# A change to a kernel

A Trainium2 kernel in raw Bass. Each change is traced through the code before it is run; then its result is given, and at the end why.

## The inputs

From the reference program:

~~~python
kernel_name = 'mk_early_fusion_d1_tok_img2048_r4_60660c'
~~~

The reference program's inputs, by name, type and shape:

~~~text
x: float32 [8, 192, 64, 2]
txt: float32 [8, 128, 512]
L0_tok_log_dt: float32 [192]
L0_tok_B_ri: float32 [192, 64, 2]
L0_tok_inv_A_real: float32 [192, 64]
L0_tok_A_imag: float32 [192, 64]
L0_attn_Wq: float32 [512, 512]
L0_attn_Wk: float32 [128, 512]
L0_attn_Wv: float32 [128, 512]
L0_attn_Wo: float32 [512, 512]
L0_attn_bo: float32 [512]
L0_ffn_w_gate: float32 [2048, 512]
L0_ffn_w_up: float32 [2048, 512]
L0_ffn_w_down: float32 [512, 2048]
~~~

## The kernel

This version passes the check below. Parts that the changes do not touch are left out, as marked.

~~~python
import math
from contextlib import ExitStack
import concourse.bass as bass
from concourse import mybir
F32 = mybir.dt.float32
BF16 = mybir.dt.bfloat16
I32 = mybir.dt.int32
ACT = mybir.ActivationFunctionType
ALU = mybir.AluOpType
AX = mybir.AxisListType
NB = 8
NH = 192
NS = 64
L = 512
TXT = 128
SEQ = NH + TXT
# ... lines 17 to 21 left out
        self.eng, self.sem, self.n, self.base = eng, sem, 0, 0
# ... lines 23 to 37 left out
def identities(nc, P):
    m = Mem(nc)
    with m.ctx:
        s = m.sem("id_step")
        with nc.Block() as block:
            @block.gpsimd
            def _(pool):
# ... lines 45 to 49 left out
                nc.gpsimd.tensor_copy(P["identb"][:], P["ident"][:]).then_inc(s, 1)
# ... lines 51 to 59 left out
def ssm_phase(nc, I, P):
# ... lines 61 to 66 left out
    with m.ctx:
# ... lines 68 to 120 left out
        S = lambda i: sm[:, i, :]
# ... lines 122 to 129 left out
        with nc.Block() as block:
# ... lines 131 to 169 left out
            def _(dve):
# ... lines 171 to 194 left out
                link(ts(S(R1), S(WC), ROUND, ROUND, ALU.add, ALU.subtract))
                link(tt(S(F1), S(WC), S(R1), ALU.subtract))
                link(ts(S(T1), S(WC), 0.5, None, ALU.mult))
                link(ts(S(R1), S(T1), ROUND, ROUND, ALU.add, ALU.subtract))
                link(tt(S(FH), S(T1), S(R1), ALU.subtract))
                link(ts(S(T2), S(F1), 0.25, None, ALU.add))
                link(ts(S(R1), S(T2), ROUND, ROUND, ALU.add, ALU.subtract))
# ... lines 202 to 204 left out
                link(ts(tb[:, 0], t3[:], ROUND, ROUND, ALU.add, ALU.subtract))
                tt(t3[:], t3[:], tb[:, 0], ALU.subtract).then_inc(s_d2a, 1)
                dve.wait_ge(s_a2d, 3)
                link(ts(S(T1), S(EX), 1.0, None, ALU.add))
# ... lines 209 to 211 left out
                link(nc.vector.scalar_tensor_tensor(S(ER), S(T2), -2.0, S(T1), ALU.mult, ALU.add))
# ... lines 213 to 215 left out
                link(tt(S(T1), S(T1), S(T2), ALU.add))
# ... lines 217 to 223 left out
                link(tt(S(T1), S(T1), S(T2), ALU.add))
# ... lines 225 to 231 left out
                link(tt(S(T1), S(T1), S(T2), ALU.add))
# ... lines 233 to 244 left out
                link(tt(GA, GA, g2, ALU.add))
# ... lines 246 to 278 left out
            def _(act):
# ... lines 280 to 282 left out
                for j in range(2):
                    act.wait_ge(s_tp, j + 1)
                    nc.scalar.copy(prm[:, 2 * j:2 * j + 2, :], PS[j][:, 0:2 * NH].rearrange("p (q h) -> p q h", q=2)).then_inc(s_prm, 1)
# ... lines 286 to 319 left out
                A(tb[:, 0, 1:3], t3[:, 1:3], ACT.Sin, scale=-TURN, bias=P["cst"][:, 2:3]).then_inc(s_a2d, 1)
                A(tb[0:64, 0, 0], t3[0:64, 0], ACT.Sin, scale=-TURN, bias=P["cst"][0:64, 2:3])
                A(tb[64:128, 1, 0], t3[64:128, 0], ACT.Sin, scale=-TURN, bias=P["cst"][64:128, 2:3]).then_inc(s_a2d, 1)
# ... lines 323 to 326 left out
                def copy_kernel(k, u):
                    act.wait_ge(s_k, k * 2 + u + 3)
                    nc.scalar.copy(KC[:, bass.ds(k * 2 * KSTEP + u * KSTEP, KSTEP), :],
# ... lines 330 to 337 left out
                for q in range(1, 16, 2):
                    act.wait_ge(s_tr, q + 1)
                    nc.scalar.copy(H0.rearrange("p t (a b) -> p b t a", a=NA)[:, 4 * q:4 * q + 4],
# ... lines 341 to 391 left out
class Count:
    def __init__(self, m, name, n):
        self.sem, self.n = m.sem(name), n
    def this(self, b, k=None):
        return (b + 1) * self.n + (self.n if k is None else k)
    def last(self, b, k=None):
        return b * self.n + (self.n if k is None else k)
def attention_phase(nc, I, P, h0d, xhd, D_, h1d, out):
# ... lines 400 to 411 left out
    with m.ctx:
# ... lines 413 to 437 left out
        ST = [m.ps(f"ST{i}", [128, 2, 512]) for i in range(2)]
        R = m.ps("R", [128, 2, 512])
        OA = m.ps("OA", [128, 512])
        PJ = m.ps("PJ", [128, 512])
        MT = OA[0:NT, 384:512]
        H0, TX, st = P["H0"], P["TX"], P["st"]
        NTI, HID, HALF = NB * SEQ // 128, 2048, 1024
        wst = [carve(HALF) for _ in range(2)]
        wqb = [carve(HALF // 2).bitcast(BF16) for _ in range(2)]
        bias = carve(L)
        hqT = [t.bitcast(BF16).rearrange("p (k t) -> p k t", k=16) for t in wst]
        DOWN = 16
        ROUNDS = {(6, 0, 1): 16, (6, 1, 1): 17, (6, 3, 1): 18, (7, 0, 1): 19, (7, 1, 7): 20, (7, 1, 8): 21, (7, 2, 7): 22, (7, 2, 8): 23}
        QUANTS = {(6, 0, 5): 16, (6, 1, 5): 17, (7, 0, 7): 18, (7, 0, 9): 19, (7, 2, 0): 20, (7, 2, 2): 21, (7, 3, 0): 22, (7, 3, 2): 23}
        LOADS = {(5, 1): (16,), (5, 2): (17,), (6, 2): (18,), (6, 3): (19,), (7, 1): (20, 21), (7, 2): (22, 23)}
        TURNS = {(5, 0): (15,), (7, 0): (16, 17), (7, 1): (18, 19), (7, 2): (20, 21), (7, 3): (22, 23)}
        dT = [qp[:].rearrange("p n s t -> p (n s t)")[:, 0:8 * L].rearrange("p (k f) -> p k f", k=8),
              xw[:, 0:4 * L].bitcast(BF16).rearrange("p (k f) -> p k f", k=8)]
        p0 = pr[0].rearrange("p k j t -> p (k j t)")
        p1 = pr[1][:].rearrange("p k j t -> p (k j t)")
        ha, hf, hc, sg, oo = [[p0[:, (2 * k + i) * L:(2 * k + i + 1) * L] for i in range(2)] for k in range(5)]
        xq = [p0[:, 10 * L + L // 2 * i:10 * L + L // 2 * (i + 1)].bitcast(BF16) for i in range(2)]
        xqT = [p0[:, 11 * L + L // 2 * i:11 * L + L // 2 * (i + 1)].bitcast(BF16).rearrange("p (c t) -> p c t", c=4) for i in range(2)]
        hid = [p1[:, HID * i:HID * (i + 1)] for i in range(2)]
        hq = [p1[:, 2 * HID + HALF * i:2 * HID + HALF * (i + 1)].bitcast(BF16) for i in range(2)]
        stt = [m.sb(f"stt{i}", [128, 6]) for i in range(2)]
# ... lines 464 to 470 stand in the diff
        rs = m.sb("rs", [128, 24])
        nb = m.sb("nb", [128, 24])
        mh = m.sb("mh", [128, 24])
        ones = m.sb("ones", [128, 128])
        tot = m.sb("tot", [128, 3])
        rsg, nbg = [t[:].rearrange("p (g c) -> p g c", c=NB) for t in (rs, nb)]
        mvg = mv[:].rearrange("p (g c) v -> p g c v", c=NB)
        GROUPS = (lambda t: t[:, :, 0], lambda t: t[:, 0, 1:], lambda t: t[:, 1:, 1:])
        s_bn = m.sem("moments_chain")
        s_var = m.sem("variances_ready")
        s_mh = m.sem("exponents_set")
        s_ve = m.sem("variances_offset")
        s_rs = m.sem("rstd_ready")
        s_nb = m.sem("offsets_ready")
        s_nr = m.sem("rows_normalised")
        s_ho = m.sem("sum_rows_stored")
        s_x1 = m.sem("second_batch_and_text_stored")
        s_xo = m.sem("norm_rows_stored")
        s_tot = m.sem("totals_ready")
        s_pm = m.sem("totals_on_all")
        s_ws = m.sem("scales_ready")
        s_inv = m.sem("inverse_scales")
        C = lambda name, n: Count(m, name, n)
        each = lambda name, n, k=NP: [C(f"{name}{i}", n) for i in range(k)]
        c_x, c_r, c_rm = C("x_loaded", 48), C("residual_loaded", 32), C("tail_residual_loaded", 16)
        c_xp, c_xT = C("x_transposed", 4), C("x_copied", 4)
        c_pj = C("projected", 5)
        c_q1, c_r1, c_q2, c_q3 = C("part1", 5), C("rest1", 5), C("part2", 5), C("part3", 5)
        c_vp, c_v = C("values_projected", 1), C("values_copied", 1)
        c_qd = each("parts_stored", 16, NP + 1)
        c_kl, c_ql = C("key_stack_loaded", 48), each("query_stack_loaded", 16 * TERMS)
        c_m, c_mr = C("scores_rows", NT * NP), C("maxima", NT * NP)
        c_mt, c_nm, c_sh = C("maxima_transposed", NP), C("shifts_split", 2 * NP), each("shifts_loaded", 32)
        c_s, c_e = C("scores", 10 * NP), C("exps", 10 * NP)
        c_av, c_oe = C("values_weighted", 8), C("outputs_copied", 8)
        c_os, c_ol, c_ul = each("outputs_stored", 32, 2), each("outputs_loaded", 32, 2), each("sums_loaded", 32, 2)
        c_rc = C("sums_inverted", NP)
        c_an = C("attention_normalised", NP)
        c_wo, c_h1, c_hs = C("out_projected", 2), C("h1_ready", 2), C("h1_stored", 32)
        c_wm, c_hm, c_hsm = C("tails_projected", 1), C("tails_ready", 1), C("tails_stored", 16)
        counts = ([c_x, c_r, c_xp, c_xT, c_pj, c_q1, c_r1, c_q2, c_q3, c_vp, c_v, c_kl, c_m, c_mr, c_mt, c_nm, c_s, c_e, c_av,
                          c_oe, c_rc, c_an, c_wo, c_h1, c_hs, c_rm, c_wm, c_hm, c_hsm] + c_qd + c_ql + c_sh + c_os + c_ol + c_ul)
        s_bo = m.sem("bias_loaded")
        s_wl = [m.sem(f"weights_half_loaded{i}") for i in range(2)]
        s_wr = m.sem("weights_rounded_plus")
        s_wc = m.sem("weights_clipped_above")
        s_wq = m.sem("weights_quantised")
        s_wt = [m.sem("weights_turned0"), m.sem("weights_turned1")]
        ca = [C("norm_rows_loaded0", 16), C("norm_rows_loaded1", 16)]
        cf = [C("sum_rows_loaded0", 16), C("sum_rows_loaded1", 16)]
        co = [C("out_stored0", 16), C("out_stored1", 16)]
        c_ch, c_ag, c_ve, c_rs, c_ce = C("norm_chain", 7), C("moments", 1), C("var_eps", 1), C("rstd", 1), C("centred", 1)
        c_ab, c_fb = C("norm_rows_biased", 1), C("sum_rows_biased", 1)
        c_xq, c_xt, c_xe = C("tile_quantised", 1), C("tile_transposed", 1), C("tile_copied", 1)
# ... lines 525 to 534 stand in the diff
                    tile(i * 2 + 2 + u, i + 1, u, lambda d: True)
            for t in range(NTI - 2, NTI + 2):
                tile(t, t // 2, t % 2, lambda d: 0 <= t + d < NTI)
        def first(tile, t, *between):
            tile(t, t // 2, t % 2, lambda d: 0 <= t + d < NTI, *between)
        def wait(eng, c, value):
            eng.wait_ge(c.sem, value)
        def batches(eng, step):
            step(0, 0, lambda d: 0 <= d < NB, 0)
            with eng.Fori(0, (NB - 4) // 2) as i:
                for u in range(2):
                    step(i * 2 + 1 + u, 1 - u, lambda d: True, None)
            for b in range(NB - 3, NB):
                step(b, b % 2, lambda d: 0 <= b + d < NB, b)
        def wait_moved(eng, c, b, p, before=0):
            wait(eng, c[p % 2], c[p % 2].this(b, 16 * (p // 2 + 1 - before)))
        def group(b, par, p, d):
            k = (p + d) // NP
            return b + k, (par + k) % 2, (p + d) % NP, k
        with nc.Block() as block:
            @block.sync
            def _(sp):
                def load_x(b):
                    bb = bass.ds(b, 1)
                    wait(sp, c_xp, c_xp.last(b))
                    for part, t0, tn in ((0, 0, 128), (1, NH, 128), (2, 128, TAIL)):
                        sp.dma_start(xb[0:tn, part, :], xhd[bb, t0:t0 + tn, :].rearrange("o p l -> (o p) l")).then_inc(c_x.sem, 16)
                def load_residual(b, par):
                    bb = bass.ds(b, 1)
                    wait(sp, c_hs, c_hs.last(b))
                    sp.dma_start(ho[:, 0, :], h0d[bb, 0:128, :].rearrange("o p l -> (o p) l")).then_inc(c_r.sem, 16)
                    sp.dma_start(ho[:, 1, :], I["txt"][bb, :, :].rearrange("o p l -> (o p) l")).then_inc(c_r.sem, 16)
                    if par == 0:
                        wait(sp, c_hsm, c_hsm.last(b))
# ... lines 569 to 573 left out
                def store_h1(b):
                    for k in range(2):
                        wait(sp, c_h1, c_h1.this(b, k + 1))
                        sp.dma_start(h1d[bass.ds(b * SEQ + NH * k, 128), :], ho[:, k, :]).then_inc(c_hs.sem, 16)
                def store_parts(b, n):
                    wait(sp, c_q3, c_q3.this(b, n + 1))
                    if n == 0:
                        wait(sp, c_kl, c_kl.last(b))
                    else:
                        wait(sp, c_ql[n - 1], c_ql[n - 1].last(b))
                    sp.dma_start(D_["parts"][n].rearrange("s x t -> x s t"), qp[:, n, :, :]).then_inc(c_qd[n].sem, 16)
                def load_queries(b, p):
                    wait(sp, c_s, c_s.last(b, 10 * p + 10))
# ... lines 587 to 591 left out
                def load_keys(b, par):
                    wait(sp, c_s, c_s.last(b, 0))
# ... lines 594 to 597 left out
                def load_shifts(b, p):
                    wait(sp, c_nm, c_nm.this(b, 2 * p + 2))
                    for n, part in enumerate((n1, n2)):
                        if n:
                            wait(sp, c_an, c_an.last(b, p + 1))
# ... lines 603 to 608 left out
                def load_outputs(b, par, p, last):
                    if last:
                        wait(sp, c_an, c_an.this(b, p - 1))
                    wait_moved(sp, c_os, b, p)
                    src = D_["outs"][p].rearrange("g (j r) t -> g j r t", j=GRP)
                    sp.dma_start(sn[p % 2], src[:, :, D:2 * D, :]).then_inc(c_ul[p % 2].sem, 16)
                    sp.dma_start(aT[par][:, p, :], src[:, :, 0:D, :]).then_inc(c_ol[p % 2].sem, 16)
                def half_at(n):
                    if n < DOWN:
                        return n // 4 % 2, n // 8 * 2 + n % 4 // 2, n % 2
                    return 2, (n - DOWN) // 2, n % 2
                def load_half(n):
                    if n >= 2:
                        sp.wait_ge(s_wq, n - 1)
                    k, r, h = half_at(n)
                    if n < DOWN:
                        src = I["w_up" if k else "w_gate"][512 * r + 256 * h:512 * r + 256 * h + 256, :].rearrange("(i p) f -> p i f", p=128)
                        sp.dma_start(wst[h].rearrange("p (i f) -> p i f", i=2), src).then_inc(s_wl[h], 16)
                    else:
                        sp.dma_start(wst[h], I["w_down"][128 * r:128 * r + 128, HALF * h:HALF * h + HALF]).then_inc(s_wl[h], 16)
                def turn_half(n):
                    k, r, h = half_at(n)
                    sp.wait_ge(s_wq, n + 1)
                    if n == DOWN:
                        wait(sp, c_pj, c_pj.this(NB - 1))
                    dst = P["uT" if k else "gT"][:, r, 8 * h:8 * h + 8, :] if n < DOWN else dT[h][:, :, 128 * r:128 * r + 128]
                    sp.dma_start(dst, wqb[h], transpose=True).then_inc(s_wt[h], 16)
                def load_rows(t, par):
                    sp.dma_start(ha[par], h1d[bass.ds(t * 128, 128), :]).then_inc(ca[par].sem, 16)
                def tile(t, half, par, has):
# ... lines 639 to 644 stand in the diff
                        sp.dma_start(hf[par], h1d[bass.ds(t * 128, 128), :]).then_inc(cf[par].sem, 16)
                    if has(-2):
                        sp.dma_start(out[bass.ds((t - 2) * 128, 128), :], oo[par]).then_inc(co[par].sem, 16)
                def step(b, par, has):
                    last = not has(1)
                    for p in range(NP):
                        if last and p == 0:
                            sp.dma_start(bias, I["bo"].partition_broadcast(128)).then_inc(s_bo, 16)
                        b3, par3, p3, k3 = group(b, par, p, 3)
                        b1, par1, p1, k1 = group(b, par, p, 1)
                        bo, paro, po, ko = group(b, par, p, -2)
                        if has(ko):
                            load_outputs(bo, paro, po, not has(k1))
                        if has(k1):
                            load_shifts(b1, p1)
                        if has(k3):
                            load_queries(b3, p3)
                        for n in TURNS.get((b, p), (4 * b + p - 5,) if 1 <= b <= 4 and b + p > 1 else ()):
                            turn_half(n)
                        for n in LOADS.get((b, p), (4 * b + p - 3,) if 3 <= 4 * b + p < 19 else ()):
                            load_half(n)
                        if p and has(1):
                            store_parts(b + 1, p + 1)
                        if p == 0 and has(1):
                            store_parts(b + 1, 0)
                        if has(-1 if p == 0 else 0):
                            store_outputs(*((b - 1, 3) if p == 0 else (b, p - 1)))
                        if last and p == 3:
# ... lines 673 to 691 left out
                    sp.dma_start(h0d[:, 96 * k:96 * k + 96, :].rearrange("c p l -> p c l"), H0[:, 8 * k:8 * k + 8, :]).then_inc(s_ho, 16)
                for c in counts:
                    sp.sem_inc(c.sem, c.n)
                store_parts(0, 0)
                store_parts(0, 1)
                load_keys(0, 0)
                load_queries(0, 0)
                store_parts(0, 2)
                load_queries(0, 1)
                store_parts(0, 3)
                sp.wait_ge(s_x1, 32)
                load_x(1)
                load_queries(0, 2)
                load_shifts(0, 0)
                store_parts(0, 4)
                for q in s_wt:
                    sp.sem_inc(q, 16)
                for b in range(NB):
                    step(b, b % 2, lambda d: 0 <= b + d < NB)
                load_outputs(NB - 1, 1, 2, True)
                store_outputs(NB - 1, 3)
                load_residual(NB - 1, 1)
                load_outputs(NB - 1, 1, 3, True)
                first(tile, 0)
                first(tile, 1)
                store_tails(NB - 1)
# ... lines 718 to 724 stand in the diff
            def _(pe):
                mm = nc.tensor.matmul
                def rows(b, par, p, i):
                    if i == 0:
                        wait(pe, c_ql[p], c_ql[p].this(b))
                        if p == 0:
                            wait(pe, c_kl, c_kl.this(b))
                    for k in range(2):
                        t = 2 * i + k
                        wait(pe, c_mr, c_mr.this(b, NT * p + t - 1))
                        mm(R[:, k, 0:SEQ], qsf[p][0:KR, 128 * t:128 * t + 128], ks[par][0:KR, 2 * p + t // 10, :], start=True, stop=True).then_inc(c_m.sem, 1)
                def transpose_maxima(b, p):
                    wait(pe, c_mr, c_mr.this(b, NT * p + NT))
                    wait(pe, c_oe, c_oe.this(b, 2 * p - 4))
                    nc.tensor.transpose(MT, mx[p % 2][:], P["ident"][:]).then_inc(c_mt.sem, 1)
                def scores(b, par, p, unit):
                    kind, u = unit // 2, unit % 2
                    n = 10 * p + unit
                    if unit == 0:
                        wait(pe, c_sh[p], c_sh[p].this(b))
                    wait(pe, c_e, c_e.this(b, n - 1))
                    for h in range(2):
                        for gp in ((kind // 2,) if kind < 4 else (0, 1)):
                            g = 2 * p + gp
                            c0, cn = CH[kind % 2] if kind < 4 else CH[2]
                            o = ST[n % 2][:, h, 0:SEQ] if kind < 4 else ST[n % 2][64 * gp:64 * gp + 64, h, 0:SEQ]
                            ins = mm(o, ks[par][:, g, c0:c0 + cn], qs[p][:, GRP * gp + 2 * u + h, :], start=True, stop=True)
                    ins.then_inc(c_s.sem, 1)
                def weighted(b, par, p, gp, ch, behind_shifts):
# ... lines 754 to 762 left out
                    for j in range(GRP):
                        if ch < 2:
                            mm(OA[32 * j:32 * j + 32, 0:SEQ], vt[par][:, ch, g, :], pr[p % 2][:, 2 * gp + ch, j, :], start=(ch == 0), stop=False)
                        else:
                            ins = mm(OA[32 * j:32 * j + 32, 0:SEQ], vt[par][64 * gp:64 * gp + 64, 2, g, :],
# ... lines 768 to 770 left out
                def transpose_x(b, c, has_before):
                    if c == 0:
                        wait(pe, c_x, c_x.this(b))
                        if has_before:
                            wait(pe, c_h1, c_h1.this(b - 3))
# ... lines 776 to 788 left out
                def project(b, n, c, par=0, has_before=False):
                    if c == 0:
# ... lines 791 to 796 left out
                        if n == 4 and has_before:
                            if par:
                                wait(pe, c_h1, c_h1.this(b - 2, 1))
# ... lines 800 to 812 left out
                def project_out(b, par, k, c, has_after):
# ... lines 814 to 817 left out
                    if c == 0:
# ... lines 819 to 822 left out
                        else:
                            wait(pe, c_h1, c_h1.this(b, 1))
# ... lines 825 to 906 left out
                                elif unit == 6:
                                    O(1, 2), O(1, 3)
                                elif unit == 8:
                                    O(2, 0), O(2, 1)
                                elif unit == 9:
                                    O(2, 2), O(2, 3)
                pe.wait_ge(s_tot, 1)
                mm(OA[:, 0:3], ones[:], tot[:], start=True, stop=True).then_inc(s_pm, 1)
                for c in range(4):
                    transpose_first(c)
                for n in range(3):
                    for c in range(4):
                        project(0, n, c)
                for i in range(3):
                    values(0, i)
                for p in range(2):
                    for unit in range(10):
                        rows(0, 0, p, unit)
                        if p == 1 and unit == 0:
                            transpose_maxima(0, 0)
                        if unit < 4:
                            project(0, 3 + p, unit)
                batches(pe, step)
                def gate_up(t, par, n):
                    wait(pe, c_mu, c_mu.this(t, n - 1) if n >= 2 else c_mu.last(t, n + 3))
                    for ps, w in ((PG, "gT"), (PU, "uT")):
# ... lines 933 to 947 stand in the diff
                        ins = mm(PD[:], hqT[par][:, 8 * h + k, :], dT[h][:, k, :], start=(h == 0 and k == 0), stop=(h == 1 and k == 7))
                    if h == 1:
                        ins.then_inc(c_dn.sem, 1)
                def transpose_rows(t, par):
                    wait(pe, c_xq, c_xq.this(t))
                    wait(pe, c_xe, c_xe.this(t - 1))
                    for c in range(4):
                        ins = nc.tensor.transpose(PX[:, c, :], xq[par][:, 128 * c:128 * c + 128], P["identb"][:])
                    ins.then_inc(c_xt.sem, 1)
# ... lines 957 to 983 stand in the diff
                for gp in range(2):
                    for ch in range(3):
                        weighted(NB - 1, 1, 3, gp, ch, False)
                for q in s_wt:
                    pe.wait_ge(q, 16 + 16 * 8)
                first(tile, -1)
                first(tile, 0)
                first(tile, 1, project_tile)
                tiles(pe, tile)
            @block.scalar
            def _(act):
                def copy_x(b, c, first=False):
                    wait(act, c_xp, c_xp.this(b, c + 1))
                    if first:
                        nc.scalar.copy(xT[:, c, 0:128], PJ[:, 0:128])
                        nc.scalar.copy(xT[:, c, 128:HEAD], PJ[:, NH:SEQ])
                        tail = PJ[:, 128:NH]
                    else:
                        nc.scalar.copy(xT[:, c, 0:HEAD], PJ[:, 0:HEAD])
                        tail = PJ[:, HEAD:SEQ]
                    nc.scalar.copy(xT[:, c, HEAD:].rearrange("p (k t) -> p k t", k=2),
                                   tail.unsqueeze(1).to_broadcast([128, 2, TAIL])).then_inc(c_xT.sem, 1)
                def part1(b, n):
                    wait(act, c_qd[n], c_qd[n].last(b))
                    wait(act, c_pj, c_pj.this(b, n + 1))
                    nc.scalar.copy(qp[:, n, 0, :], PJ[:, 0:SEQ]).then_inc(c_q1.sem, 1)
                def part2(b, n):
                    wait(act, c_r1, c_r1.this(b, n + 1))
                    nc.scalar.copy(qp[:, n, 1, :], rr[:]).then_inc(c_q2.sem, 1)
                def values(b, par):
                    wait(act, c_vp, c_vp.this(b))
                    nc.scalar.copy(vt[par][:, :, :, 0:16], PJ[:, 0:384].rearrange("p (s g d) -> p s g d", s=3, g=KVH)).then_inc(c_v.sem, 1)
                def copy_outputs(b, p, gp):
                    if gp == 0:
                        wait_moved(act, c_os, b, p, 1)
                    wait(act, c_av, c_av.this(b, 2 * p + gp + 1))
                    nc.scalar.copy(os_[p % 2][:, gp, :], OA[:, 0:SEQ]).then_inc(c_oe.sem, 1)
                def step(b, par, has, known):
                    for p in range(NP):
# ... lines 1023 to 1027 left out
                        for unit in range(10):
                            n = 10 * p + unit
                            if has(0):
                                if unit == 0:
                                    wait(act, c_av, c_av.last(b, 6 + 2 * p) if p < 2 else c_av.this(b, 2 * (p - 1)))
# ... lines 1033 to 1073 left out
                def round_half(n, h, w):
                    act.wait_ge(s_wl[h], 16 * ((n - h) // 2 + 1) if w == 2 else n * 8 + 16 - 8 * h)
                    nc.scalar.activation(wst[h], wst[h], ACT.Identity, scale=P["inv"][:, w:w + 1], bias=P["cst"][:, 0:1]).then_inc(s_wr, 1)
                def normalise_text(c):
                    nc.scalar.activation(TX[:, c, :], TX[:, c, :], ACT.Identity, scale=rs[:, c:c + 1], bias=nb[:, c:c + 1]).then_inc(s_nr, 1)
                def normalise_rows(c):
                    for k in range(2):
                        n = NB * (k + 1) + c
                        nc.scalar.activation(H0[:, NB * k + c, :], H0[:, NB * k + c, :], ACT.Identity,
                                             scale=rs[0:96, n:n + 1], bias=nb[0:96, n:n + 1]).then_inc(s_nr, 1)
# ... lines 1084 to 1086 left out
                for v in vt:
                    nc.scalar.activation(v[:, :, :, 16:32], P["ident"][:, 0:1].unsqueeze(2).unsqueeze(3).to_broadcast([128, 3, KVH, 16]),
                                         ACT.Copy, scale=0.0, bias=1.0)
# ... lines 1090 to 1098 left out
                    normalise_text(c)
                part1(0, 2)
                part2(0, 2)
                values(0, 0)
                for c in range(4, NB):
                    normalise_text(c)
                act.wait_ge(s_nr, 7)
                act.dma_start(xhd[1:, NH:, :].rearrange("c p l -> p c l"), TX[:, 1:, :]).then_inc(s_x1, 16)
                act.wait_ge(s_nb, 2)
                act.wait_ge(s_ho, 32)
                normalise_rows(1)
                normalise_rows(2)
                part1(0, 3)
                part2(0, 3)
                normalise_rows(3)
                normalise_rows(4)
                normalise_rows(5)
                part1(0, 4)
                part2(0, 4)
                normalise_rows(6)
                normalise_rows(7)
                act.wait_ge(s_inv, 1)
                act.wait_ge(s_x1, 32)
                act.wait_ge(s_xo, 16 * (NB - 2))
                batches(act, step)
                for gp in range(2):
# ... lines 1125 to 1131 stand in the diff
                            wait(act, c_ih, c_ih.this(t))
# ... lines 1133 to 1154 stand in the diff
                tiles(act, tile)
            @block.gpsimd
            def _(pool):
                tt = nc.gpsimd.tensor_tensor
                def part3(b, n):
                    wait(pool, c_q2, c_q2.this(b, n + 1))
                    tt(qp[:, n, 2, :], rr[:], qp[:, n, 1, :], ALU.subtract).then_inc(c_q3.sem, 1)
                def normalise(b, par, p):
                    wait_moved(pool, c_ol, b, p)
                    wait(pool, c_rc, c_rc.this(b, p + 1))
                    if par == 0 and p == 0:
                        wait(pool, c_wm, c_wm.last(b))
                    tt(aT[par][:, p, 0:HEAD], aT[par][:, p, 0:HEAD], sn[p % 2][:, 0:HEAD], ALU.mult)
                    tt(tl[:, p, TAIL * par:TAIL * par + TAIL], aT[par][:, p, HEAD:], sn[p % 2][:, HEAD:], ALU.mult).then_inc(c_an.sem, 1)
                def step(b, par, has, known):
                    for p in range(NP):
                        bo, paro, po, ko = group(b, par, p, -2)
                        if has(1):
                            part3(b + 1, p + 1 if p else 0)
                        if p == 0 and has(1):
                            part3(b + 1, 1)
                        if has(ko):
                            normalise(bo, paro, po)
                def rstd(g):
                    pool.wait_ge(s_var, g + 1)
                    v, r = GROUPS[g](mvg[:, :, :, 1]), GROUPS[g](rsg)
                    nc.gpsimd.tensor_scalar(r, v, LN_EPS, None, ALU.add).then_inc(s_ve, 1)
                    pool.wait_ge(s_ve, g + 1)
                    tt(r, r, GROUPS[g](mh[:].rearrange("p (g c) -> p g c", c=NB)), ALU.pow).then_inc(s_rs, 1)
                nc.gpsimd.memset(mh[:], -0.5).then_inc(s_mh, 1)
                pool.wait_ge(s_mh, 1)
                rstd(0)
                rstd(1)
                part3(0, 0)
                part3(0, 1)
                part3(0, 2)
                rstd(2)
                part3(0, 3)
                part3(0, 4)
                batches(pool, step)
                def tile(t, half, par, has):
                    if has(2):
# ... lines 1197 to 1211 stand in the diff
                first(tile, -1)
                normalise(NB - 1, 1, 3)
                first(tile, 0)
                first(tile, 1)
                tiles(pool, tile)
            @block.vector
            def _(dve):
                tt = nc.vector.tensor_tensor
                def rest1(b, n):
                    wait(dve, c_q1, c_q1.this(b, n + 1))
                    wait(dve, c_q3, c_q3.this(b, n))
                    tt(rr[:], PJ[:, 0:SEQ], qp[:, n, 0, :], ALU.subtract).then_inc(c_r1.sem, 1)
                def maximum(b, p, i):
                    if i == 0:
                        wait(dve, c_mt, c_mt.this(b, p - 1) if p >= 2 else c_mt.last(b, p + 3))
                    for t in range(2 * i, 2 * i + 2):
                        wait(dve, c_m, c_m.this(b, NT * p + t + 1))
                        nc.vector.reduce_max(mx[p % 2][:, t:t + 1], R[:, t % 2, 0:SEQ], axis=AX.X).then_inc(c_mr.sem, 1)
                def shifts(b, p):
                    wait(dve, c_mt, c_mt.this(b, p + 1))
                    wait(dve, c_sh[(p - 2) % NP], c_sh[(p - 2) % NP].this(b) if p >= 2 else c_sh[p + 2].last(b))
                    a, c = n1[p % 2], n2[p % 2]
                    nc.vector.tensor_scalar(a[:], MT, -1.0, None, ALU.mult).then_inc(c_nm.sem, 1)
                    wait(dve, c_nm, c_nm.this(b, 2 * p + 1))
                    nc.vector.scalar_tensor_tensor(c[:], MT, -1.0, a[:], ALU.mult, ALU.subtract).then_inc(c_nm.sem, 1)
                def invert(b, p, k):
# ... lines 1238 to 1243 left out
                def add_residual(b, k):
# ... lines 1245 to 1247 left out
                    tt(ho[:, k, :], PJ[:], ho[:, k, :], ALU.add).then_inc(c_h1.sem, 1)
                def add_tails(b):
                    wait(dve, c_rm, c_rm.this(b))
                    wait(dve, c_wm, c_wm.this(b))
                    tt(ho[:, 2, :], PJ[:], ho[:, 2, :], ALU.add).then_inc(c_hm.sem, 2)
# ... lines 1253 to 1279 left out
                def quantise_half(n, h):
                    dve.wait_ge(s_wr, n + 1)
                    dve.wait_ge(s_wt[h], n * 8 + 16 - 8 * h)
# ... lines 1283 to 1304 left out
                nc.vector.tensor_scalar(P["ws"][:], OA[:, 0:3], 1.0 / (2048 * 512), LN_EPS, ALU.mult, ALU.add).then_inc(s_ws, 1)
# ... lines 1306 to 1340 left out
                ts, stn = nc.vector.tensor_scalar, nc.vector.scalar_tensor_tensor
                def row_moments(t, par):
                    wait(dve, c_ab, c_ab.this(t))
                    nc.vector.bn_stats(stt[par][:], ha[par]).then_inc(c_ch.sem, 1)
                    wait(dve, c_ch, c_ch.this(t, 1))
                    nc.vector.memset(sc[par][:, VE:VE + 1], LN_EPS)
                    nc.vector.bn_aggr(sc[par][:, MEAN:VAR + 1], stt[par][:]).then_inc(c_ag.sem, 1)
                def row_scale(t, par):
                    s = lambda k: sc[par][:, k:k + 1]
                    def link(ins, k):
                        ins.then_inc(c_ch.sem, 1)
                        wait(dve, c_ch, c_ch.this(t, k))
                    wait(dve, c_ce, c_ce.this(t))
                    link(nc.vector.tensor_reduce(s(AM), hc[par], axis=AX.X, op=ALU.max, apply_absolute_value=True), 2)
                    wait(dve, c_rs, c_rs.this(t))
                    link(ts(s(SX), s(AM), s(RS), 1.0 / 127.0, ALU.mult, ALU.mult), 3)
                    link(ts(s(SX), s(SX), LN_EPS, None, ALU.add), 4)
                    link(nc.vector.reciprocal(s(IX), s(SX)), 5)
                    link(tt(s(IX), s(IX), s(RS), ALU.mult), 6)
                def round_rows(t, par):
                    s = lambda k: sc[par][:, k:k + 1]
                    tt(s(SXG), s(SX), P["ws"][:, 0:1], ALU.mult)
                    tt(s(SXU), s(SX), P["ws"][:, 1:2], ALU.mult)
                    ts(hc[par], hc[par], s(IX), ROUND, ALU.mult, ALU.add).then_inc(c_ch.sem, 1)
                    wait(dve, c_ch, c_ch.this(t, 7))
                    ts(xq[par], hc[par], ROUND, 127.0, ALU.subtract, ALU.min).then_inc(c_xq.sem, 1)
# ... lines 1367 to 1381 stand in the diff
                            wait(dve, c_fb, c_fb.this(t - 2))
                            wait(dve, co[par], co[par].last(half - 1))
                            stn(oo[par], PD[:], s(SHD), hf[par], ALU.mult, ALU.add).then_inc(c_o.sem, 1)
                        between(n)
                    if has(0):
                        wait(dve, c_mu, c_mu.this(t))
                        nc.vector.tensor_reduce(s(AM2), hid[par], axis=AX.X, op=ALU.max, apply_absolute_value=True).then_inc(c_hch.sem, 1)
                        wait(dve, c_hch, c_hch.this(t, 1))
                        ts(s(SH), s(AM2), 1.0 / 127.0, LN_EPS, ALU.mult, ALU.add).then_inc(c_hch.sem, 1)
# ... lines 1391 to 1398 stand in the diff
                def add_tile(n):
                    if n == 0:
                        add_tails(NB - 1)
                    elif n < 3:
                        add_residual(NB - 1, n - 1)
                first(tile, -2)
                first(tile, -1, lambda n: n == 2 and invert_all(2))
                first(tile, 0, lambda n: n == 2 and invert_all(3))
                first(tile, 1, add_tile)
                tiles(dve, tile)
def program(nc, I, out):
    P = {}
    h0d = nc.dram_tensor("h0_scratch", (NB, NH, L), F32, kind="Internal").ap()
    xhd = nc.dram_tensor("xh_scratch", (NB, SEQ, L), F32, kind="Internal").ap()
    h1d = nc.dram_tensor("h1_scratch", (NB * SEQ, L), F32, kind="Internal").ap()
    D_ = {"parts": [nc.dram_tensor(f"parts_scratch{n}", (3, 128, SEQ), BF16, kind="Internal").ap() for n in range(5)],
          "outs": [nc.dram_tensor(f"outs_scratch{p}", (2, 128, SEQ), F32, kind="Internal").ap() for p in range(4)]}
    m = Mem(nc)
    with m.ctx:
        P["ident"] = m.sb("ident", [128, 128])
        P["identb"] = m.sb("identb", [128, 128], BF16)
        P["cst"] = m.sb("cst", [128, 3])
        P["ws"] = m.sb("ws", [128, 3])
        P["inv"] = m.sb("inv", [128, 3])
        P["acc"] = m.sb("acc", [128, 3, 4])
        P["st"] = m.sb("st", [128, 24, 6])
# ... lines 1425 to 1452 left out
~~~

## The check

Each version is built for the chip and then run in the instruction-level simulator with its race detector on. The run must end, and the outputs must be finite and agree with the reference within bounds. A version can fail by a data race, a semaphore race, a deadlock, NaN or inf, wrong values, a read of memory that it has not written, or a refusal by the build. The simulator fills memory that was never written with NaN and refuses most reads of bytes that still belong to an earlier tile.

## Change 1, to the kernel above

~~~diff
--- before.py
+++ after.py
@@ -464,7 +464,6 @@
         sc = [m.sb(f"sc{i}", [128, 16]) for i in range(2)]
         PG, PU = [[t[:, i, :] for i in range(2)] for t in ST]
         PX = R[:, 0, :].bitcast(BF16).rearrange("p (c t) -> p c t", c=8)
-        PH = [t.bitcast(BF16).rearrange("p (c t) -> p c t", c=8) for t in (R[:, 1, :], OA[:])]
         PD = PJ
         MEAN, VAR, RS, AM, SX, IX, SXG, SXU, AM2, SH, IH, SHD, VE = range(13)
         mv = m.sb("mv", [128, 24, 2])
@@ -525,10 +524,10 @@
         c_gu, c_si, c_mu = C("gate_up", 4), C("silu", 4), C("hidden", 4)
         c_hch, c_ih = C("hidden_chain", 2), C("hidden_scale", 1)
         c_ht1, c_ht2 = C("h_rounded_plus", 2), C("h_rounded", 2)
-        c_htp, c_hc = C("h_transposed", 2), [C("h_copied0", 1), C("h_copied1", 1)]
+        c_hc = [[C(f"h_turned{i}{h}", 16) for h in range(2)] for i in range(2)]
         c_dn, c_o = C("down", 1), C("out_ready", 1)
         counts += ca + cf + co + [c_ch, c_ag, c_ve, c_rs, c_ce, c_ab, c_fb, c_xq, c_xt, c_xe, c_gu, c_si, c_mu, c_hch, c_ih,
-                                  c_ht1, c_ht2, c_htp, c_dn, c_o] + c_hc
+                                  c_ht1, c_ht2, c_dn, c_o] + c_hc[0] + c_hc[1]
         def tiles(eng, tile):
             with eng.Fori(0, (NTI - 4) // 2) as i:
                 for u in range(2):
@@ -639,6 +638,13 @@
                     if has(2):
                         wait(sp, c_xq, c_xq.this(t))
                         load_rows(t + 2, par)
+                    if has(-1):
+                        for h in range(2):
+                            wait(sp, c_ht2, c_ht2.this(t - 1, h + 1))
+                            if has(-3):
+                                wait(sp, c_dn, c_dn.this(t - 3))
+                            sp.dma_start(hqT[1 - par][:, 8 * h:8 * h + 8, :], hq[1 - par][:, HALF * h:HALF * h + HALF], transpose=True
+                                         ).then_inc(c_hc[1 - par][h].sem, 16)
                     if has(-2):
                         wait(sp, c_o, c_o.this(t - 2))
                     if has(0):
@@ -718,7 +724,8 @@
                 store_h1(NB - 1)
                 wait(sp, c_hs, c_hs.this(NB - 1))
                 wait(sp, c_hsm, c_hsm.this(NB - 1))
-                tiles(sp, tile)
+                for t in range(2, NTI + 2):
+                    first(tile, t)
                 for c in co:
                     wait(sp, c, c.this(NTI // 2 - 1))
             @block.tensor
@@ -933,15 +940,8 @@
                         for c in range(4):
                             ins = mm(ps[n % 2], xqT[par][:, c, :], P[w][:, n, c::4, :], start=(c == 0), stop=(c == 3))
                     ins.then_inc(c_gu.sem, 1)
-                def transpose_hidden(t, par, h):
-                    wait(pe, c_ht2, c_ht2.this(t, h + 1))
-                    wait(pe, c_hc[h], c_hc[h].last(t))
-                    for c in range(8):
-                        k = 8 * h + c
-                        ins = nc.tensor.transpose(PH[h][:, c, :], hq[par][:, 128 * k:128 * k + 128], P["identb"][:])
-                    ins.then_inc(c_htp.sem, 1)
-                def down(t, par, h):
-                    wait(pe, c_hc[h], c_hc[h].this(t))
+                def down(t, half, par, h):
+                    wait(pe, c_hc[par][h], c_hc[par][h].this(half))
                     if h == 0:
                         wait(pe, c_o, c_o.this(t - 1))
                     for k in range(8):
@@ -957,27 +957,18 @@
                 def tile(t, half, par, has, between=lambda n: None):
                     if has(0):
                         wait(pe, c_xe, c_xe.this(t))
-                        gate_up(t, par, 0)
-                        between(0)
-                    if has(-2):
-                        down(t - 2, par, 1)
-                    if has(0):
-                        for n in (1, 2):
+                    for n in range(4):
+                        if n == 3 and has(1):
+                            transpose_rows(t + 1, 1 - par)
+                        if has(0):
                             gate_up(t, par, n)
                             between(n)
-                    if has(-1):
-                        transpose_hidden(t - 1, 1 - par, 0)
-                    if has(0):
-                        gate_up(t, par, 3)
-                    if has(1):
-                        transpose_rows(t + 1, 1 - par)
-                    if has(-1):
-                        if not has(-2):
-                            wait(pe, c_h1, c_h1.this(NB - 1))
-                            for q in s_wt:
-                                pe.wait_ge(q, 16 + 16 * 12)
-                        down(t - 1, 1 - par, 0)
-                        transpose_hidden(t - 1, 1 - par, 1)
+                        if n < 2 and has(-2):
+                            if n == 0 and not has(-3):
+                                wait(pe, c_h1, c_h1.this(NB - 1))
+                                for q in s_wt:
+                                    pe.wait_ge(q, 16 + 16 * 12)
+                            down(t - 2, half - 1, par, n)
                 def project_tile(k):
                     for c in range(4):
                         project_out(NB - 1, 1, k, c, False)
@@ -1125,7 +1116,7 @@
                     copy_outputs(NB - 1, 3, gp)
                 nc.scalar.activation(P["acc"][:, 0, 0:1], P["cst"][:, 2:3], ACT.Silu)
                 A = nc.scalar.activation
-                def round_hidden(t, par, k):
+                def round_hidden(t, half, par, k):
                     h = slice(1024 * (k // 2), 1024 * (k // 2) + 1024)
                     if k % 2 == 0:
                         if k == 0:
@@ -1133,22 +1124,16 @@
                         A(hid[par][:, h], hid[par][:, h], ACT.Identity, scale=sc[par][:, IH:IH + 1], bias=P["cst"][:, 0:1]).then_inc(c_ht1.sem, 1)
                     else:
                         wait(act, c_ht1, c_ht1.this(t, k // 2 + 1))
+                        wait(act, c_hc[par][k // 2], c_hc[par][k // 2].last(half))
                         A(hq[par][:, h], hid[par][:, h], ACT.Identity, bias=P["cst"][:, 1:2]).then_inc(c_ht2.sem, 1)
-                def copy_hidden(t, par, h):
-                    wait(act, c_htp, c_htp.this(t, h + 1))
-                    nc.scalar.copy(hqT[par][:, 8 * h:8 * h + 8, :], PH[h]).then_inc(c_hc[h].sem, 1)
                 def tile(t, half, par, has):
-                    if has(-2):
-                        copy_hidden(t - 2, par, 1)
                     for n in range(4):
-                        if has(-1):
-                            if n == 3:
-                                copy_hidden(t - 1, 1 - par, 0)
-                            for k in ((0,), (1, 2), (3,), ())[n]:
-                                round_hidden(t - 1, 1 - par, k)
                         if has(0):
                             wait(act, c_gu, c_gu.this(t, n + 1))
                             A(sg[n % 2], PG[n % 2], ACT.Silu, scale=sc[par][:, SXG:SXG + 1]).then_inc(c_si.sem, 1)
+                        if has(-1):
+                            for k in ((0, 1), (2,), (3,), ())[n]:
+                                round_hidden(t - 1, half if par else half - 1, 1 - par, k)
                 act.wait_ge(s_wq, 24)
                 first(tile, 0)
                 first(tile, 1)
@@ -1197,15 +1182,15 @@
                         s = lambda k: sc[par][:, k:k + 1]
                         wait(pool, ca[par], ca[par].this(half + 1))
                         tt(ha[par], ha[par], bias, ALU.add).then_inc(c_ab.sem, 1)
-                    if has(0):
-                        wait(pool, cf[par], cf[par].this(half))
-                        tt(hf[par], hf[par], bias, ALU.add).then_inc(c_fb.sem, 1)
                     if has(2):
                         wait(pool, c_ag, c_ag.this(t + 2))
                         tt(s(VE), s(VAR), s(VE), ALU.add).then_inc(c_ve.sem, 1)
                         wait(pool, c_ve, c_ve.this(t + 2))
                         tt(s(RS), s(VE), mh[:, 0:1], ALU.pow).then_inc(c_rs.sem, 1)
                         tt(hc[par], ha[par], s(MEAN).to_broadcast([128, L]), ALU.subtract).then_inc(c_ce.sem, 1)
+                    if has(0):
+                        wait(pool, cf[par], cf[par].this(half))
+                        tt(hf[par], hf[par], bias, ALU.add).then_inc(c_fb.sem, 1)
                 pool.wait_ge(s_bo, 16)
                 first(tile, -2)
                 normalise(NB - 1, 1, 2)
@@ -1367,15 +1352,16 @@
                 def tile(t, half, par, has, between=lambda n: None):
                     s = lambda k: sc[par][:, k:k + 1]
                     for n in range(4):
-                        if has(1) and n == 3:
+                        if has(1) and n == 2:
                             wait(dve, c_xt, c_xt.this(t + 1))
                             ts(xqT[1 - par], PX[:, 0:4, :], -128.0, None, ALU.max).then_inc(c_xe.sem, 1)
+                        if has(2) and n == 3:
+                            row_moments(t + 2, par)
                         if has(0):
                             wait(dve, c_si, c_si.this(t, n + 1))
                             stn(hid[par][:, 512 * n:512 * n + 512], PU[n % 2], s(SXU), sg[n % 2], ALU.mult, ALU.mult).then_inc(c_mu.sem, 1)
                         if has(1) and n == 0:
                             row_scale(t + 1, 1 - par)
-                        if has(1) and n == 1:
                             round_rows(t + 1, 1 - par)
                         if has(-2) and n == 1:
                             wait(dve, c_dn, c_dn.this(t - 2))
@@ -1391,8 +1377,6 @@
                         wait(dve, c_hch, c_hch.this(t, 2))
                         nc.vector.reciprocal(s(IH), s(SH)).then_inc(c_ih.sem, 1)
                         tt(s(SHD), s(SH), P["ws"][:, 2:3], ALU.mult)
-                    if has(2):
-                        row_moments(t + 2, par)
                 def invert_all(p):
                     for k in range(4):
                         invert(NB - 1, p, k)
~~~

### Trace

1. The diff, in order.
 - `PH` goes (views of R bank 1 and `OA`).
 - `c_htp` goes. `c_hc` becomes four DMA counts of 16.
 - SP `tile` gains two transposing DMAs from `hq` to `hqT`, with waits on `c_ht2` and `c_dn`.
 - SP `tiles` is unrolled in Python.
 - PE: `transpose_hidden` goes, `down` takes `half`, and `tile` becomes one loop over n of 0..3.
 - ACT: `copy_hidden` goes, and `round_hidden` waits on `c_hc` and is moved.
 - Pool: the bias add on `hf` moves down.
 - DVE: the `xqT` copy moves to n=2, `round_rows` to n=0, `row_moments` to n=3.

2. Do the `c_hc` counts match? `this(b) = (b+1)*16+16` and `last(b) = b*16+16`. `sp.sem_inc(c.sem, c.n)` primes each to 16, since `counts` includes `c_hc[0] + c_hc[1]`. Tile 0's transpose brings `c_hc[0][h]` to 32, and `down(0, ...)` runs in PE tile 2 (half 1) with `half - 1 = 0`, so it waits for 32. In tile 3, `down(1)` waits on `c_hc[1]` for 32. The last, `down(23)` in tile 25 (half 12), uses 11 and waits for 208 = 16 + 12*16. ACT's `half if par else half - 1` gives half 0 for tile 0 from t=1, and half 0 for tile 1 from t=2. Its `last` leaves only one DMA per semaphore in flight, so no partial count of another DMA can fill it.

3. Is the transposing DMA legal and laid out the same way? The existing call is `sp.dma_start(dst, wqb[h], transpose=True)`, from [128,1024] bf16 to [128,8,128]; the new one has that shape. `hqT[p,k,t] = hq[t,128k+p]`, which is the block order of the removed PE transposes and what `dT[h][:, k, :]` contracts with. The Trainium skill's DMA page requires SP or ACT, 2-byte data, an SBUF target and a partition count in multiples of 16; all hold. Both old and new transposes printed are on SP, one stream, so its warning about two streams is met.

4. Who else touches `hqT` and `hq`? `hqT` aliases `wst`. SP's first write follows `c_ht2` of tile 0, which ACT raises after `act.wait_ge(s_wq, 24)`, so the staged weights have been consumed. A rewrite for tile t-1 waits `c_dn.this(t - 3)`, the last reader of that parity. `hq[par]` is rewritten only after `c_hc[par][k // 2].last(half)`. All three are ordered by semaphores.

5. Can SP block the others? SP tile 1 waits `c_ht2.this(0, 2)`, which ACT gives at n=2 of its tile 1, after `c_gu.this(1, 3)`. PE reaches that gate_up after projecting the last batch for k=0 and 1. The residual loads were issued before `first(tile, 0)`, and `load_rows(3)` precedes the new wait in SP tile 1. `store_tails` and `store_h1` come later and feed none of those steps. The printed lines show no cycle here.

6. Does DVE n=2 deadlock on `c_xt.this(t + 1)`? PE runs `transpose_rows(t + 1)` at n=3, before gate_up 3. Gate_up 2 needs only `c_mu(t,1)`, raised at DVE n=0. `c_xq(t+1)` is raised by `round_rows` at n=0. `c_dn(t-2)`, needed at DVE n=1, comes from PE `down` after gate_up 1. It closes for the first, middle and last trips.

7. Do the moved DVE and pool blocks overwrite live data? `row_moments(t + 2, par)` writes MEAN, VAR and VE of `sc[par]`; the pool's use for tile t preceded `c_xq(t)`, which DVE itself has passed. SXG for t+1 is written after `c_si(t-1, 4)` was met. These moves have their orderings.

8. Next, `between` on PE. Removed: `between(0)` after gate_up 0, then `for n in (1, 2):` with `between(n)`, then gate_up 3 with no `between`. So `first(tile, 1, project_tile)` ran `project_tile` for 0, 1, 2. The new text is `for n in range(4):` ... `if has(0): gate_up(t, par, n)` and `between(n)`. Tile 1 has `has(0)` true, so `project_tile(3)` is now called. Is it guarded? Its whole body is `for c in range(4): project_out(NB - 1, 1, k, c, False)`. DVE's `add_tile` guards with `elif n < 3`; this one has no guard.

9. What does k=3 mean to `project_out`? The counts are `c_wm` of 1 and `c_wo` of 2 per batch: tails, then two 128-row heads. The other printed calls are `O(1, 2)` to `O(2, 3)`, and DVE consumes k=0 as tails and k=1, 2 as `ho[:, 0]` and `ho[:, 1]`. No third head exists: `aT[par]` is loaded from rows of SEQ = 320, split at HEAD = 256 with a 64-wide tail. A head slice for k=3 would be columns 256:384, past 320; clipped, it would be 64 columns against a 128-row output. The line forming the operand is left out, so whether the builder stops there cannot be read directly.

10. If it built, would it be ordered? The printed branch for the later head is `else: wait(pe, c_h1, c_h1.this(b, 1))`. With k=3 the same value would already be met by the first residual add. PE would then write `PJ` (bank of `PD`) after gate_up 3, which waits only for `c_mu(1, 2)`, raised at DVE n=1. DVE's second `tt(ho[:, k, :], PJ[:], ...)` runs after its n=2 hidden step, so nothing printed holds PE back from overwriting `PJ` under it.

11. Weighing: the DMA transposes, counts and moved blocks close. The extra `project_tile(3)` is called on every build and, unless `project_out` returns early, asks for a third head that the 320-token data does not have. A refused slice or a mismatched matmul operand comes before any run, so a build refusal is forecast first; the unordered write of `PJ` is the next candidate. A hidden early exit in `project_out` is the only way out.

Verdict before the run: the build refuses it (chance of passing: 14 in 100).

### Result

The version failed with a data race.

~~~text
PsumBankConflict: PSUM bank conflict (core 0): PE WRITE(attention_PJ) and the earlier DVE READ(attention_PJ) both use PSUM bank 7, partitions 0-31, and nothing orders them: the earlier instruction is DVE instruction #1170 and engine PE is only synchronized with DVE instructions through #1169.
Prior Instruction I-10364 : DVE TensorTensor wait:S[attention_out_projected]>=18 out=[dt.float32@attention_ho_set+512:[[1536, 128], [1, 512]]] in=[dt.float32@attention_PJ_set:[[512, 128], [1, 512]], dt.float32@attention_ho_set+512:[[1536, 128], [1, 512]]] op=AluOpType.add  update:S[attention_h1_ready]++1
Current Instruction I-6214 :  PE Matmult wait:S[attention_out_ready]>=R[PE_tmp_6211] out=[dt.float32@attention_PJ_set:[[512, 128], [1, 512]]] in=[dt.bfloat16@attention_qp_set:[[4800, 128], [1, 512]], dt.bfloat16@room_set+16640:[[24576, 128], [1, 128]]] start_tensor_calc=True stop_tensor_calc=False tile_size=(128, 128) tile_position=(0, 0) 
~~~

## Trying a fix

The PE writer is the first matmul of `down(0, ...)` in tile 2: its operands are `dT[0]` in `qp` and `hqT`, and its wait is `c_o`. The earlier reader is DVE #1170, the second `add_residual` of batch 7 (`c_wo` 7*2+2+2 = 18... in units of this count, 8*2+2). PE knows DVE only through the hidden step before it, from `gate_up(2, 0, 0)` on `c_mu.last(2, 3)`. The change moved the `c_h1` and `s_wt` waits under `not has(-3)`. That first holds at t=2, which PE emits in the `tiles` loop with `lambda d: True`, so they vanish. A repair must emit both waits before that loop; there they run once. Step 8's `project_tile(3)` is not in the message, so likely a left-out line stops it, but the call is unwanted and is guarded too.

~~~diff
--- before.py
+++ after.py
@@ -963,10 +963,7 @@
                         if has(0):
                             gate_up(t, par, n)
-                            between(n)
+                            if n < 3:
+                                between(n)
                         if n < 2 and has(-2):
-                            if n == 0 and not has(-3):
-                                wait(pe, c_h1, c_h1.this(NB - 1))
-                                for q in s_wt:
-                                    pe.wait_ge(q, 16 + 16 * 12)
                             down(t - 2, half - 1, par, n)
                 def project_tile(k):
@@ -981,4 +978,7 @@
                 first(tile, 0)
                 first(tile, 1, project_tile)
+                wait(pe, c_h1, c_h1.this(NB - 1))
+                for q in s_wt:
+                    pe.wait_ge(q, 16 + 16 * 12)
                 tiles(pe, tile)
             @block.scalar
~~~

`c_h1.this(NB - 1)` is 18, the increment of #1170 itself, so `down(0)` is ordered after it. The `s_wt` value 208 is twelve turns plus the priming 16, which orders the reads of `dT`. Neither wait can deadlock: DVE reaches the second add with the projection and `transpose_rows(2)` already issued, and the turns were issued in `step`. The main risk is a second fault in the new DMA path that this one hid. Chance of passing: 84 in 100.

The patched version passed the check.

The run confirms the ordering; the patched version was not run on a chip. The patch cures the fault. It holds tile 2's first `gate_up` behind the second residual add, which the fault does not need; the kernel before the change did so too. "A repair must emit both waits before that loop" is too strict: building PE's tiles with true bounds, as SP's now are, should emit them at t=2 just before `down(0, ...)` (not run). Also, `not has(-3)` alone holds at t = -1, 0 and 1 as well; it is together with `has(-2)` that it holds only at t=2. The `n < 3` guard rests on a guess at left-out lines and was not tested alone.

## Why change 1 failed

A wait written under a predicate exists only if the predicate is true where that engine's tile is built. In the new PE `tile`, `has(-2)` and `not has(-3)` needs true bounds at t=2, but PE builds only -1, 0 and 1 through `first`. SP's tiles were unrolled, so its own `has(-3)` guard works. Before the change the PE guard was `has(-1)` and `not has(-2)`, true at t=1 under `first`, and it protected `PJ` there.

A chip could be harmed: by the Trainium skill's PSUM page, a TensorE write meeting a VectorE read in one bank and quadrant raises a collision, and the read mostly returns wrong data.

The trace in hindsight. No step visited the moved wait. Step 1 omits it, and step 8 lists the removed PE block only for `between`. Nothing asked at which t `not has(-3)` holds under `has(-2)`; the printed `tile(i * 2 + 2 + u, i + 1, u, lambda d: True)` answers it. Step 2 also gets its last trip wrong: `NTI` is 8 * 320 // 128 = 20, so the last is `down(19)` in tile 21 (half 10), which waits for 176 = 16 + 10*16; the counts still match.

Step 10 named the right victim, the second `tt(ho[:, k, :], PJ[:], ...)`, but the wrong writer: the message's PE instruction waits on `attention_out_ready`, which among the printed PE lines `down` does. Steps 8 and 9 do find an extra call, `project_tile(3)`. It did not stop the build, so step 11's refusal did not follow, and the message does not name it. The patched version no longer makes the call, so its pass does not show whether the call did harm.

The same missing block held `s_wt` to 208 = 16 + 16*12. DVE's last such wait is `23 * 8 + 16 - 8` = 192, so that wait alone does not cover the last turned part of `dT`. The patched version has that wait.

To carry over. When a one-time wait hangs on a `has(...)` predicate and either the predicate or the tile of the work it guards changes, evaluate the predicate at that tile for that engine, since the hardware loop here passes `lambda d: True` even on its first trip.
